# A change to a kernel

A Trainium2 kernel in raw Bass. Each change is traced through the code before it is run; then its result is given, and at the end why.

## The inputs

From the reference program:

~~~python
kernel_name = 'mk_flamingo_gated_d1_seqx_r8_36f369'
~~~

The reference program's inputs, by name, type and shape:

~~~text
x: float32 [16, 256, 128]
ctx_1024: float32 [16, 1601, 128]
g_xattn: float32 [1]
g_ffn: float32 [1]
L0_xattn_wq_w: float32 [128, 128]
L0_xattn_wq_b: float32 [128]
L0_xattn_wk_w: float32 [128, 128]
L0_xattn_wk_b: float32 [128]
L0_xattn_wv_w: float32 [128, 128]
L0_xattn_wv_b: float32 [128]
L0_xattn_dense_w: float32 [128, 128]
L0_xattn_dense_b: float32 [128]
L0_ffn_gate_W: float32 [128, 8]
L0_ffn_W1: float32 [8, 128, 64]
L0_ffn_b1: float32 [8, 64]
L0_ffn_W2: float32 [8, 64, 128]
L0_ffn_b2: float32 [8, 128]
L0_ffn_Ws1: float32 [128, 64]
L0_ffn_bs1: float32 [64]
L0_ffn_Ws2: float32 [64, 128]
L0_ffn_bs2: float32 [128]
L0_ffn_route_scale: float32 []
~~~

## The kernel

This version passes the check below. Parts that the changes do not touch are left out, as marked.

~~~python
from contextlib import ExitStack
import numpy as np
import concourse.bass as bass
from concourse import mybir
BATCH, SEQ, D, CTX, HEADS = 16, 256, 128, 1601, 16
DH = D // HEADS
PAIRS = HEADS // 2
QTILES = SEQ // 128
TILES = BATCH * QTILES
CHUNK = 512
CHUNKS = BATCH * SEQ // CHUNK
EXPERTS, HID = 8, 64
GELU_TILES = EXPERTS * HID // 128
EPS = 1e-5
SCALE = float(DH) ** -0.5
KTILES = (CTX + 127) // 128
KEYS = [min(128, CTX - 128 * t) for t in range(KTILES)]
RUN, RUNS = 512, CTX // 512
REST = CTX - RUN * RUNS
KRUN = [(0, 401), (401, 400), (801, 400), (1201, 400)]
# ... lines 21 to 24 left out
SIDE = 64
# ... lines 26 to 31 left out
GP = PAIRS // 2
STEPS = 2 * BATCH
UNITS = KTILES * GP
SCORE_PAIRS = UNITS // 2
# ... lines 36 to 42 stand in the diff
GROUPS = [(0, RUN), (RUN, RUN), (2 * RUN, CTX - 2 * RUN)]
FIRST_RUNS = [0, 1, 2]
OP_DMAS = 2 * (len(PLACES) + 1)
OUT_DMAS = 3
MAX_DMAS = 8
PART_STORES = 4
Q_STORES = 2 * len(Q_STORED)
# ... lines 50 to 55 stand in the diff
AX = mybir.AxisListType
F32 = mybir.dt.float32
BF16 = mybir.dt.bfloat16
PLAN = (
# ... lines 60 to 65 left out
    before = {"v": [phase - 1] if phase % 2 else [], "k": [phase - 1] if phase % 2 else [],
              "f": list(range(1, phase)), "y": [0] if phase == 1 else [], "c": [0] if phase == 1 else []}
    return sum(PLAN[p].count(letter) for p in before.get(letter, []))
def order(s):
# ... lines 70 to 72 left out
    values = iter(range(2 * (KTILES * s - 1), 2 * (KTILES * (s + 1) - 1)))
# ... lines 74 to 107 left out
        elif letter in "yc":
# ... lines 109 to 115 left out
ORDER = {s: order(s) for s in range(FIRST, LAST + 1)}
# ... lines 117 to 127 left out
    for kind, unit in ORDER[s]:
# ... lines 129 to 138 left out
ORDER[-2], ORDER[-1] = first_maxima()
for s in (0, 1):
    ORDER[s] = [event for event in ORDER[s] if event not in ORDER[-1]]
ORDER[0] = with_more_maxima(0, SUNITS + S_TURN, 4)
ORDER[1] = with_more_maxima(1, 2 * SUNITS + S_TURN + 4, S_AHEAD - S_TURN - 4)
ORDER[0].insert(len(ORDER[0]) // 4, ("A", ("QT", 1, 0)))
ORDER[0].insert(len(ORDER[0]) * 2 // 5, ("A", ("QP", 1, 0)))
# ... lines 146 to 161 stand in the diff
def step_of(unit):
    return next(s for s in ORDER if any(u == unit for _, u in ORDER[s]))
def ring_a():
    at, n = {}, 0
    for kind, unit in PROLOGUE + [event for s in ORDER for event in ORDER[s]]:
        if kind in "AP":
            at[unit] = n
            n += 2 if kind == "P" else 1
    return at
def slots_b():
    slot, free, own, last, held, n = {}, {}, {}, [0] * BB, None, 0
    for kind, unit in [event for s in ORDER for event in ORDER[s]]:
        unit = ("S", unit, 0) if kind == "S" else unit
        if kind in "SBY":
# ... lines 176 to 179 left out
        if kind in "SBZ":
            n += 1
            own[unit] = last[slot[unit]] = n
        if kind == "Z":
            held = None
    return slot, free, own
A_AT = ring_a()
B_SLOT, B_FREE, B_DONE = slots_b()
def a_done(kind, n, i=0):
    return A_AT[kind, n, i] + 1
def score_done(unit):
# ... lines 191 to 196 stand in the diff
    s, i = n // SUNITS, n % SUNITS
    if i >= FULL:
        return s, i - FULL, None, None
    if s == 0:
        return s, i % QTILES, i // QTILES % GP, FIRST_RUNS[i // (GP * QTILES)]
    return s, i // RUNS % QTILES, i // (QTILES * RUNS), i % RUNS
def flamingo_block(nc, x, ctx_t, wq, wk, wv, wd, bq, bk, bv, bd, g_attn, g_ffn,
                   gate_w, w1, ws1, w2, ws2, b1, bs1, b2s, route, ident_in, earlier_in, pick_in, out):
    with ExitStack() as ctx:
        def sb(name, shape, dt=F32):
            return ctx.enter_context(nc.sbuf_tensor(name, shape, dt))
        def sem(name):
            return ctx.enter_context(nc.semaphore(name))
# ... lines 210 to 214 left out
        a_ps = [ctx.enter_context(nc.psum_tensor(f"a_ps{i}", [128, 512], F32)) for i in range(AB)]
        o_ps = ctx.enter_context(nc.psum_tensor("o_ps", [128, 512], F32))
        b_ps = [ctx.enter_context(nc.psum_tensor(f"b_ps{i}", [128, 2, 512], F32)) for i in range(BB)]
        wq_s, wk_s, wv_s, wd_s = (sb(n, [128, 128]) for n in ("wq_s", "wk_s", "wv_s", "wd_s"))
        bq_s, bk_s, gx_s, gf_s, route_s = (sb(n, [128, 1]) for n in ("bq_s", "bk_s", "gx_s", "gf_s", "route_s"))
        one, minus_half = sb("one", [128, 1]), sb("minus_half", [128, 4])
        tgx, tgf = sb("tgx", [128, 1]), sb("tgf", [128, 1])
        bv_s, bd_s = sb("bv_s", [128, 128]), sb("bd_s", [128, 128])
        bv_p, bv_t = sb("bv_p", [128, 128]), sb("bv_t", [128, 128])
        ident, earlier = sb("ident", [128, 128]), sb("earlier", [128, EXPERTS, EXPERTS])
        gate_s, w1_s, ws1_s = sb("gate_s", [128, EXPERTS]), sb("w1_s", [128, EXPERTS * HID]), sb("ws1_s", [128, HID])
        w2_s, ws2_s = sb("w2_s", [128, GELU_TILES, 128]), sb("ws2_s", [HID + EXPERTS + 1, 128])
        b1_s, bs1_s = sb("b1_s", [128, GELU_TILES]), sb("bs1_s", [HID, 1])
        x_s = sb("x_s", [128, TILES, 128])
        norms = ("q", "f")
        stats = {w: sb(f"stats_{w}", [128, 4, 6]) for w in norms}
        mv = {w: sb(f"mv_{w}", [128, 4, 2]) for w in norms}
        eps = {w: sb(f"eps_{w}", [128, 4]) for w in norms}
        rstd = {w: sb(f"rstd_{w}", [128, 4]) for w in norms}
        xn = {w: sb(f"xn_{w}", [128, 4, 128]) for w in norms}
        xn_t = {w: sb(f"xn_t_{w}", [128, CHUNK]) for w in norms}
# ... lines 236 to 252 left out
        score = sb("score", [128, 4, EXPERTS])
        beats, ties = sb("beats", [128, 4, EXPERTS, EXPERTS]), sb("ties", [128, 4, EXPERTS, EXPERTS])
        rank, wsum, winv = sb("rank", [128, 4, EXPERTS]), sb("wsum", [128, 4]), sb("winv", [128, 4])
        g_tok = sb("g_tok", [128, 4, EXPERTS])
        g_all = sb("g_all", [128, GELU_TILES, CHUNK])
        hid = sb("hid", [128, GELU_TILES, CHUNK])
        hid_s = sb("hid_s", [HID + EXPERTS + 1, CHUNK])
        g_t, spare = hid_s[HID:HID + EXPERTS, :], sb("spare", [1, 1])
        y_s = sb("y_s", [128, 4, 128])
# ... lines 262 to 269 left out
        bn_seq, rstd_done, xn_ready = ({w: sem(f"{n}_{w}") for w in norms}
                                       for n in ("bn_seq", "rstd_done", "xn_ready"))
# ... lines 272 to 277 left out
        a_filled, a_taken, b_filled, b_taken, p_used = (sem(n) for n in ("a_filled", "a_taken", "b_filled", "b_taken",
                                                                         "p_used"))
        nm_ready, k_chain, ident_cast = sem("nm_ready"), sem("k_chain"), sem("ident_cast")
        o_copied, o_written, o_in = sem("o_copied"), sem("o_written"), [sem(f"o_in{i}") for i in range(2)]
        den_done, r_written, r_in, attn_done = sem("den_done"), sem("r_written"), sem("r_in"), sem("attn_done")
        gate_seq, g_written, g_in, gated = sem("gate_seq"), sem("g_written"), sem("g_in"), sem("gated")
        out_done = sem("out_done")
        inv_seq, pick_filled, pick_taken = sem("inv_seq"), sem("pick_filled"), sem("pick_taken")
        y_filled, y_done = sem("y_filled"), sem("y_done")
# ... lines 287 to 330 left out
        def move_maxima(engine, s, sides=range(2)):
# ... lines 332 to 338 left out
        def set_ones(engine, buffers):
            engine.wait_ge(row_set, 1)
            for i in buffers:
                for side in range(2):
                    engine.dma_start(k_op[i][SIDE * side + ROWS:SIDE * side + MROWS, :, :],
                                     k_row[:, :].unsqueeze(1).broadcast_to([3, GP, CTX])).then_inc(k_ones[i], 16)
        def split_first_run(engine, chain, i, done, copy):
            engine.wait_ge(a_taken, a_done("K", 0, i))
            k0, n_keys = KRUN_0[i]
            whole, parts = k_t[:, k0:k0 + n_keys], [k_parts[:, part, k0:k0 + n_keys] for part in range(3)]
            copy(parts[0], whole).then_inc(chain, 1)
            engine.wait_ge(chain, done + 1)
            engine.tensor_tensor(whole, whole, parts[0], ALU.subtract).then_inc(chain, 1)
            engine.wait_ge(chain, done + 2)
# ... lines 353 to 358 stand in the diff
            def load(dst, src):
                return sp.dma_start(dst[tuple([slice(None)] * len(src.shape))], src)
            def load_tokens(c0, c1, arrived):
                for c in range(c0, c1):
                    sp.dma_start(x_s[:, 4 * c:4 * c + 4, :], x[:, 4 * c:4 * c + 4, :]).then_inc(arrived, 16)
            def load_first_run(i):
                cols = slice(GROUPS[i][0], sum(GROUPS[i]))
                sp.dma_start(kctx[:, cols], ctx_t[0, :, cols]).then_inc(run_in[i], 16)
# ... lines 367 to 378 left out
            def load_keys(s, cols, arrived):
                b, g = s // 2, s % 2
                kd = k_dram[b % 2].rearrange("n (d p) a c -> (n d) p a c", p=PAIRS)
                for side in range(2):
                    pairs = slice(GP * g + 2 * side, GP * g + 2 * side + 2)
                    for r0, r1 in PLACES:
                        to = slice(SIDE * side + DH * r0, SIDE * side + DH * r1)
# ... lines 386 to 393 left out
            def move_outputs(s):
# ... lines 395 to 406 left out
                for side in range(2):
                    to = slice(64 * side + 32 * h, 64 * side + 32 * h + 32)
# ... lines 409 to 471 left out
            for s in range(FIRST, LAST + 1):
# ... lines 473 to 495 left out
                if s % 4 == 1 and 0 <= (s - 9) // 4 < CHUNKS - 1:
                    c = (s - 9) // 4
                    sp.wait_ge(b_taken, b_done("FY", c, 3))
                    sp.dma_start(out[:, 4 * c:4 * c + 4, :], y_s[:, :, :]).then_inc(out_done, 16)
            for i in (0, 2):
                sp.wait_ge(y_done, i + 2)
                sp.dma_start(out[:, TILES - 4 + i:TILES - 2 + i, :], y_s[:, i:i + 2, :]).then_inc(out_done, 16)
            sp.wait_ge(out_done, 16 * (CHUNKS + 1))
        @block.gpsimd
        def _(pool):
            pool.memset(one[:, :], 1.0).then_inc(ones_set, 1)
            pool.memset(minus_half[:, :], -0.5).then_inc(ones_set, 1)
            def ones(like, rows_of=slice(0, 128)):
# ... lines 509 to 511 left out
                return factor.broadcast_to(list(like.shape))
            def split3(chain, done, whole, parts):
                pool.tensor_tensor(parts[0], whole, ones(whole, slice(0, whole.shape[0])), ALU.mult).then_inc(chain, 1)
                pool.wait_ge(chain, done + 1)
                pool.tensor_tensor(whole, whole, parts[0], ALU.subtract).then_inc(chain, 1)
                pool.wait_ge(chain, done + 2)
                pool.tensor_tensor(parts[1], whole, ones(whole, slice(0, whole.shape[0])), ALU.mult).then_inc(chain, 1)
                pool.wait_ge(chain, done + 3)
                pool.tensor_tensor(parts[2], whole, parts[1], ALU.subtract).then_inc(chain, 1)
# ... lines 521 to 526 stand in the diff
                    pool.wait_ge(a_filled, a_done({"q": "QT", "f": "FT"}[w], c - 1))
                tiles = slice(4 * c, 4 * c + 4)
                pool.tensor_tensor(xn[w][:, :, :], x_s[:, tiles, :], mv[w][:, :, 0:1].broadcast_to([128, 4, 128]),
                                   ALU.subtract).then_inc(xn_seq[w], 1)
                pool.wait_ge(xn_seq[w], c + (w == "f"))
                pool.tensor_tensor(xn[w][:, :, :], xn[w][:, :, :], rstd[w][:, :].unsqueeze(2)
                                   .broadcast_to([128, 4, 128]), ALU.mult).then_inc(xn_ready[w], 1)
            def add_bias(c):
                pool.wait_ge(bias_seq, 4)
                pool.wait_ge(xn_ready["q"], c + 1)
                tiles = slice(4 * c, 4 * c + 4)
                pool.tensor_tensor(x_s[:, tiles, :], x_s[:, tiles, :],
                                   bd_s[:, :].unsqueeze(1).broadcast_to([128, 4, 128]), ALU.add).then_inc(biased, 1)
            def divide(b):
# ... lines 541 to 543 left out
                if b > 0:
                    pool.wait_ge(b_filled, b_done("D", b - 1))
                pool.tensor_tensor(attn[:, :], num[:, :], den_all[:, :], ALU.mult).then_inc(attn_done, 1)
            def apply_gates(c):
                pool.wait_ge(a_taken, a_done("FH", c, 4))
                pool.wait_ge(g_in, 32 * (c + 1))
                pool.tensor_tensor(hid[:, :, :], hid[:, :, :], g_all[:, :, :], ALU.mult).then_inc(gated, 1)
            def split_keys(b, i):
                pool.wait_ge(a_taken, a_done("K", b, i))
                if i == 0:
                    keys_stored(pool, b - 1)
                cols = slice(KRUN[i][0], KRUN[i][0] + KRUN[i][1])
                split3(k_chain, 4 * (len(KRUN) * (b - 1) + i), k_t[:, cols], [k_parts[:, n, cols] for n in range(3)])
            def split_queries(c):
                pool.wait_ge(a_taken, a_done("QP", c))
# ... lines 559 to 564 left out
            pool.memset(hid_s[:, :], 1.0).then_inc(v_ones, 1)
            pool.memset(nm_parts[:, :, :], 0.0).then_inc(v_ones, 1)
            inverse_root("q", 0)
            pool.wait_ge(q_chain, 4)
            for i in (2, 3):
                split_first_run(pool, k_second, i, 4 * (i - 2),
# ... lines 571 to 580 stand in the diff
                    inverse_root("q", (s + 6) // 4)
                    normalise("q", (s + 6) // 4)
                    add_bias((s + 6) // 4)
                if s % 4 == 3 and 0 <= (s - 7) // 4 < CHUNKS - 1:
# ... lines 585 to 597 left out
        def _(act):
            def exponential(unit):
                at, keys = score_done(unit) - 1, KEYS[unit % UNITS // GP]
                act.wait_ge(a_filled, at + 1)
                if unit >= PB:
                    act.wait_ge(p_used, unit + 1 - PB)
                act.activation(probs[0:keys, unit % PB, :], a_ps[at % AB][0:keys, :], ACT.Exp,
                               scale=SCALE).then_inc(a_taken, 1)
            def copy_outputs(s):
                act.wait_ge(p_used, UNITS * (s + 1))
                if s >= 2:
                    act.wait_ge(o_written, 16 * (s - 1))
                act.activation(o_s[s % 2][:, :], o_ps[:, :], ACT.Copy).then_inc(o_copied, 1)
# ... lines 611 to 617 stand in the diff
                    k0, n_keys = key_run(n, i)
                    if i == 0 and n > 0:
                        keys_split(act, n - 1)
                    op = act.activation(k_t[:, k0:k0 + n_keys], bank[:, 0:n_keys], ACT.Identity, bias=bk_s[:, 0:1])
                elif kind == "V":
                    t0, t1 = VRUN[i]
                    if i == 0 and n >= 2:
                        act.wait_ge(p_used, 2 * UNITS * (n - 1))
                    op = act.activation(v_op[n % 2][0:KEYS[t0], t0:t1, :, 0:16],
                                        bank[0:KEYS[t0], 0:128 * (t1 - t0)].rearrange("p (t m c) -> p t m c",
# ... lines 628 to 651 stand in the diff
            act.wait_ge(key_in, 16 * len(keys))
            for kind, unit in PROLOGUE:
                if unit == ("QT", 0, 0):
# ... lines 655 to 659 left out
            act.activation(tgf[:, :], gf_s[:, :], ACT.Tanh).then_inc(tanh_done, 1)
# ... lines 661 to 678 left out
        def _(pe):
            def fold_bias():
                pe.wait_ge(bias_seq, 1)
                pe.transpose(o_ps[:, 0:128], bv_p[:, :], ident[:, :]).then_inc(bias_ps, 1)
                pe.wait_ge(bias_seq, 2)
                pe.matmul(o_ps[:, 0:128], bv_t[:, :], wd_s[:, :], start=True, stop=True).then_inc(bias_ps, 1)
                pe.wait_ge(bias_seq, 3)
            def a_unit(kind, n, i):
                at = A_AT[kind, n, i]
                bank = a_ps[at % AB]
                if at >= AB:
# ... lines 690 to 697 stand in the diff
                    last = pe.matmul(bank[:, :], wq_s[:, :], xn_t["q"][:, :], start=True, stop=True)
                elif kind == "AT":
                    pe.wait_ge(b_taken, b_done("OT", 1))
                    for t in range(QTILES):
# ... lines 702 to 719 stand in the diff
                    else:
                        pe.wait_ge(kctx_in, 16 * n)
                    k0, n_keys = key_run(n, i)
                    last = pe.matmul(bank[:, 0:n_keys], wk_s[:, :], kctx[:, k0:k0 + n_keys], start=True, stop=True)
                else:
                    pe.wait_ge(vctx_in, 16 * (n + 1))
                    for t in range(*VRUN[i]):
                        last = pe.matmul(bank[0:KEYS[t], 128 * (t % 4):128 * (t % 4) + 128],
                                         vctx[:, 128 * t:128 * t + KEYS[t]], wv_s[:, :], start=True, stop=True)
                last.then_inc(a_filled, 1)
            def b_slot(unit):
                if B_FREE[unit] > 0:
                    pe.wait_ge(b_taken, B_FREE[unit])
                return b_ps[B_SLOT[unit]]
            def dense(b):
# ... lines 735 to 737 left out
                else:
                    pe.wait_ge(a_taken, a_done("AT", b))
                for t in range(QTILES):
                    last = pe.matmul(slot[:, 0, 128 * t:128 * t + 128], attn[:, 128 * t:128 * t + 128],
                                     wd_s[:, :], start=True, stop=True)
                last.then_inc(b_filled, 1)
            def turn_outputs(h):
                slot = b_slot(("OT", h, 0))
                pe.wait_ge(o_copied, STEPS - 1 + h)
                for i in range(2 * QTILES):
                    cols = slice(SEQ * (i % 2) + 128 * (i // 2), SEQ * (i % 2) + 128 * (i // 2) + 128)
                    last = pe.transpose(slot[:, 0, 128 * i:128 * i + 128], o_s[h][:, cols], ident[:, :])
                last.then_inc(b_filled, 1)
            def keep_busy(n, bank=b_ps[0][:, 1, :]):
# ... lines 752 to 796 stand in the diff
                    if i == 0:
                        pe.wait_ge(gated, c + 1)
                    y = b_slot(("FY", c, i))[:, 0, 0:128]
                    for m in range(3):
                        pe.matmul(y, hid[:, m, tok], w2_s[:, m, :], start=(m == 0), stop=False)
                else:
                    y = b_ps[B_SLOT["FY", c, i]][:, 0, 0:128]
                    pe.matmul(y, hid[:, 3, tok], w2_s[:, 3, :], start=False, stop=False)
                    pe.matmul(y, hid_s[:, tok], ws2_s[:, :], start=False, stop=True).then_inc(b_filled, 1)
            def row_scores(n):
# ... lines 807 to 818 left out
                for p, to, k0, n_keys in parts:
                    for side in range(2):
                        rows = slice(SIDE * side, SIDE * side + ROWS)
                        last = pe.matmul(slot[:, side, to:to + n_keys], q_op[buf][rows, p, 128 * t:128 * t + 128],
                                         k_op[buf][rows, p, k0:k0 + n_keys], start=True, stop=True)
                last.then_inc(b_filled, 1)
            def score_pair(n):
                s, i, at = n // SCORE_PAIRS, 2 * (n % SCORE_PAIRS), A_AT[n]
# ... lines 827 to 833 left out
                for a in range(2):
                    slot = 2 * (i % GP // 2) + a
                    for side in range(2):
                        rows = slice(SIDE * side, SIDE * side + MROWS)
                        last = pe.matmul(a_ps[(at + side) % AB][0:KEYS[t], SEQ * a:SEQ * a + SEQ],
# ... lines 839 to 842 left out
            def values(n, sides):
                s, t = n // KTILES, n % KTILES
                if sides[0] == 0:
                    if t == 0:
                        pe.wait_ge(a_taken, a_done("V", s // 2, 3))
                        if s > 0:
                            pe.wait_ge(o_copied, s)
                    pe.wait_ge(a_taken, score_done(GP * n + GP - 1))
                cols = slice(SEQ * sides[0], SEQ * (sides[-1] + 1))
                for i in range(GP):
                    j, unit = PAIR_OF[i], GP * n + i
                    last = pe.matmul(o_ps[32 * j:32 * j + 32, cols], v_op[s // 2 % 2][0:KEYS[t], t, GP * (s % 2) + j, :],
                                     probs[0:KEYS[t], unit % PB, cols], start=(t == 0 and sides[0] == 0),
                                     stop=(t == KTILES - 1), skip_group_check=True)
                    if sides[-1] == 1:
                        last.then_inc(p_used, 1)
# ... lines 859 to 866 left out
            for s in range(FIRST, LAST + 1):
# ... lines 868 to 870 left out
                for kind, unit in ORDER[s]:
                    if kind == "P":
                        score_pair(unit)
                    elif kind == "V":
                        values(unit // 2, [unit % 2])
                    elif kind == "W":
                        values(unit, [0, 1])
                    elif kind == "S":
# ... lines 879 to 903 stand in the diff
                dve.wait_ge(fold_in, 16 * len(folds))
                dve.tensor_copy(bv_p[:, :].rearrange("p (s m d) -> p s m d", s=2, d=DH),
                                bv_s[:, :].rearrange("p (m s d) -> p s m d", s=2, d=DH)).then_inc(bias_seq, 1)
                dve.wait_ge(bias_ps, 1)
                dve.tensor_copy(bv_t[:, :], o_ps[:, 0:128]).then_inc(bias_seq, 1)
                dve.wait_ge(bias_ps, 2)
                dve.tensor_tensor(bd_s[:, :], bd_s[:, :], o_ps[:, 0:128], ALU.add).then_inc(bias_seq, 1)
                dve.wait_ge(tanh_done, 2)
# ... lines 912 to 923 stand in the diff
                    last = dve.bn_aggr(mv[w][:, t, :], stats[w][:, t, :])
# ... lines 925 to 935 stand in the diff
            def divide_tokens(h):
                unit = b_ps[B_SLOT["OT", h, 0]][:, 0, :].rearrange("q (i j r) -> q i j r", i=4, r=32)
                dve.wait_ge(b_filled, b_done("OT", h))
                dve.reciprocal(sum_inv[:, :, :], unit[:, :, :, 16]).then_inc(inv_seq, 1)
                dve.wait_ge(inv_seq, h + 1)
                for side in range(2):
                    last = dve.tensor_tensor(attn_tok[:, :, side, h], unit[:, side::2, :, DH * side:DH * side + DH],
# ... lines 943 to 996 stand in the diff
                dve.wait_ge(b_filled, b_done("D", b))
                tiles = slice(2 * b, 2 * b + 2)
                dve.scalar_tensor_tensor(out=x_s[:, tiles, :].rearrange("p t d -> p (t d)"),
                                         in0=b_ps[B_SLOT["D", b, 0]][:, 0, 0:2 * 128], scalar=tgx[:, 0:1],
                                         in1=x_s[:, tiles, :].rearrange("p t d -> p (t d)"),
                                         op0=ALU.mult, op1=ALU.add).then_inc(b_taken, 1)
            def add_ffn(c, i):
                if i == 0 and c > 0:
                    dve.wait_ge(out_done, 16 * c)
                dve.wait_ge(b_filled, b_done("FY", c, i))
                dve.scalar_tensor_tensor(out=y_s[:, i, :], in0=b_ps[B_SLOT["FY", c, i]][:, 0, 0:128],
                                         scalar=tgf[:, 0:1], in1=x_s[:, 4 * c + i, :], op0=ALU.mult,
                                         op1=ALU.add).then_inc(b_taken, 1)
            def maximum(n):
                s, t, p, c = score_run(n)
                slot, done, i = b_ps[B_SLOT["S", n, 0]], b_done("S", n), n % SUNITS
                dve.wait_ge(b_filled, done)
# ... lines 1014 to 1066 left out
            dve.tensor_copy(ident_b[:, :], ident[:, :]).then_inc(ident_cast, 1)
            fold_bias()
            gates = []
            for s in range(FIRST, LAST + 1):
# ... lines 1071 to 1073 left out
                for kind, unit in ORDER[s]:
                    if kind in "SBZ":
                        if s % 2 == 0 and 1 <= s // 2 < BATCH and n == min(9, dense_at[0]):
                            invert_sums(s // 2 - 1)
                        if kind == "S":
                            maximum(unit)
                        elif unit[0] == "OT":
                            divide_tokens(unit[1])
                        elif kind == "B":
# ... lines 1083 to 1093 stand in the diff
                        else:
                            add_ffn(unit[1], unit[2])
                        n += 1
                        if s % 4 == 2 and n == 2 and 1 < (s + 6) // 4 < CHUNKS:
                            dve.wait_ge(x_in[2], 16 * (CHUNKS - 2))
# ... lines 1099 to 1108 stand in the diff
                    statistics("q", 1)
# ... lines 1110 to 1118 stand in the diff
    a = {n: np.asarray(v) for n, v in inputs.items()}
    def column(v):
        return v.reshape(-1, 1)
    def rows(v):
        return np.broadcast_to(v.reshape(1, -1), (128, v.size))
    sdp = np.arange(D).reshape(PAIRS, 2 * DH).T.reshape(-1)
    spd = np.arange(D).reshape(PAIRS, 2, DH).transpose(1, 0, 2).reshape(-1)
    earlier = np.tril(np.ones((EXPERTS, EXPERTS), np.float32), -1)
    pick = np.zeros((EXPERTS, GELU_TILES, 128), np.float32)
# ... lines 1128 to 1156 left out
~~~

## The check

Each version is built for the chip and then run in the instruction-level simulator with its race detector on. The run must end, and the outputs must be finite and agree with the reference within bounds. A version can fail by a data race, a semaphore race, a deadlock, NaN or inf, wrong values, a read of memory that it has not written, or a refusal by the build. The simulator fills memory that was never written with NaN and refuses most reads of bytes that still belong to an earlier tile.

## Change 1, to the kernel above

~~~diff
--- before.py
+++ after.py
@@ -36,7 +36,7 @@
 FULL = GP * QTILES * RUNS
 SUNITS = FULL + QTILES
 S_AHEAD = 10
-BUSY = {"V": 6, "OT": 5, "AT": 4, "FY": 8, "FT": 5}
+BUSY = 6
 S_TURN = 4
 S_ALONE = 12
 FILL = {SUNITS - 1: 4, SUNITS: 0, SUNITS + 1: 0, SUNITS + 2: 0, SUNITS + 3: 4}
@@ -50,6 +50,7 @@
 FIRST, LAST = -2, 4 * CHUNKS + 5
 AB, BB, PB = 3, 2, 8
 GATE_OPS = 12
+FFN_UNITS = GELU_TILES + 1
 DIVIDE_AT = [3, 3]
 ALU = mybir.AluOpType
 ACT = mybir.ActivationFunctionType
@@ -146,16 +147,24 @@
 def last_steps():
     c, b = CHUNKS - 1, BATCH - 1
     during = ORDER[STEPS - 1]
+    during.insert(len(during) * 3 // 32, ("A", ("FT", c, 0)))
+    during.insert(len(during) * 6 // 32, ("A", ("FL", c, 0)))
     during.insert(len(during) // 3, ("B", ("OT", 0, 0)))
-    for i in range(2):
+    for i in range(4):
         for at, half in enumerate("YZ"):
-            during.insert(len(during) * (16 + 6 * i + 3 * at) // 32, (half, ("FY", c - 1, i)))
-    ORDER[STEPS] = [e for e in ORDER[STEPS] if e[0] in "VW"] + [("B", ("OT", 1, 0)), ("A", ("AT", b, 0)),
-                                                               ("B", ("D", b, 0))]
-    ORDER[STEPS] += [(half, ("FY", c - 1, i)) for i in (2, 3) for half in "YZ"]
-    ORDER[STEPS + 1] = [("A", ("FT", c, 0)), ("A", ("FL", c, 0))]
-    ORDER[STEPS + 2] = [("A", ("FH", c, i)) for i in range(GELU_TILES + 1)]
-    ORDER[STEPS + 3] = [("A", ("FG", c, 0))]
+            during.insert(len(during) * (13 + 4 * i + 2 * at) // 32, (half, ("FY", c - 1, i)))
+    first = [("A", ("FH", c, m)) for m in range(GELU_TILES + 1)]
+    second = [("A", ("FH", c, FFN_UNITS + m)) for m in range(GELU_TILES + 1)]
+    spread, grow = ([[("T", (kind, h, m)) for m in range(GELU_TILES)] for h in range(2)] for kind in ("SP", "GR"))
+    shared, added = ([("T", (kind, h, 0)) for h in range(2)] for kind in ("HS", "YA"))
+    ORDER[STEPS] = [e for e in ORDER[STEPS] if e[0] in "VW"] + [("B", ("OT", 1, 0)), first[0], ("A", ("AT", b, 0)),
+                                                               spread[0][0], ("B", ("D", b, 0)), first[1]]
+    ORDER[STEPS] += [spread[0][1], first[2], ("T", ("NT", 1, 0)), spread[0][2], first[3], spread[0][3], first[4],
+                     ("A", ("FG", c, 0))]
+    ORDER[STEPS + 1] = [("A", ("FT", c, 1)), grow[0][0], ("A", ("FL", c, 1))]
+    ORDER[STEPS + 2] = [grow[0][1], second[0], grow[0][2], second[1], shared[0], grow[0][3]] + second[2:]
+    ORDER[STEPS + 3] = [spread[1][0], spread[1][1], grow[1][0], added[0], spread[1][2], grow[1][1], ("A", ("FG", c, 1)),
+                        spread[1][3], grow[1][2], shared[1], grow[1][3], added[1]]
     for s in range(STEPS + 4, LAST + 1):
         ORDER[s] = []
 last_steps()
@@ -191,6 +200,12 @@
     return A_AT[unit // 2] + unit % 2 + 1
 def b_done(kind, n, i=0):
     return B_DONE[kind, n, i]
+def ffn_tiles(c, h):
+    return range(2 * h, 2 * h + 2) if c == CHUNKS - 1 else range(4)
+def tiles_slice(tiles):
+    return slice(tiles[0], tiles[-1] + 1)
+def tokens_of(tiles):
+    return slice(128 * tiles[0], 128 * tiles[-1] + 128)
 def key_run(n, i):
     return KRUN[i] if n else KRUN_0[i]
 def score_run(n):
@@ -353,6 +368,11 @@
             copy(parts[1], whole).then_inc(chain, 1)
             engine.wait_ge(chain, done + 3)
             engine.tensor_tensor(parts[2], whole, parts[1], ALU.subtract).then_inc(chain, 1)
+        def last_gates(m):
+            bank = b_ps[0][:, 1, :] if m % 2 else o_ps
+            return bank[:, SEQ * (m // 2):SEQ * (m // 2) + SEQ]
+        def last_y(t):
+            return b_ps[1][:, 1 - t // 2, 128 * (t % 2):128 * (t % 2) + 128]
         block = ctx.enter_context(nc.Block())
         @block.sync
         def _(sp):
@@ -521,6 +541,11 @@
             def inverse_root(w, c):
                 pool.wait_ge(bn_seq[w], 6 * (c + 1))
                 pool.tensor_tensor(rstd[w][:, :], rstd[w][:, :], minus_half[:, :], ALU.pow).then_inc(rstd_done[w], 1)
+            def last_inverse_root(h):
+                pool.wait_ge(bn_seq["f"], 6 * (CHUNKS - 1) + 4 * (h + 1))
+                tiles = tiles_slice(ffn_tiles(CHUNKS - 1, h))
+                pool.tensor_tensor(rstd["f"][:, tiles], rstd["f"][:, tiles], minus_half[:, tiles],
+                                   ALU.pow).then_inc(rstd_done["f"], 1)
             def normalise(w, c):
                 pool.wait_ge(rstd_done[w], c + 1)
                 if c > 0:
@@ -571,10 +596,11 @@
                                 lambda part, whole: pool.tensor_tensor(part, whole, ones(whole), ALU.mult))
             for s in range(FIRST, LAST + 1):
                 b = s // 2
-                if s % 4 == 1 and 0 <= (s - 5) // 4 < CHUNKS:
+                if s % 4 == 1 and 0 <= (s - 5) // 4 < CHUNKS - 1:
                     inverse_root("f", (s - 5) // 4)
-                    if s < STEPS:
-                        normalise("f", (s - 5) // 4)
+                    normalise("f", (s - 5) // 4)
+                if s in (STEPS - 1, STEPS + 1):
+                    last_inverse_root((s - STEPS + 1) // 2)
                 if s == -1:
                     add_bias(0)
                 if s == -1 or s % 4 == 2 and 1 < (s + 6) // 4 < CHUNKS:
@@ -611,7 +637,7 @@
             def aux_unit(kind, n, i):
                 at = A_AT[kind, n, i]
                 bank = a_ps[at % AB]
-                if kind == "FH" and i == 0:
+                if kind == "FH" and i % FFN_UNITS == 0:
                     act.activation(spare[:, :], one[0:1, :], ACT.Gelu)
                 act.wait_ge(a_filled, at + 1)
                 if kind == "K":
@@ -628,24 +654,34 @@
                                                                                       t=t1 - t0, c=16), ACT.Copy)
                 elif kind == "AT":
                     op = act.activation(attn[:, :], bank[:, 0:SEQ], ACT.Copy)
-                elif kind in ("QT", "FT"):
-                    op = act.activation(xn_t[kind[0].lower()][:, :], bank[:, :], ACT.Copy)
+                elif kind == "QT":
+                    op = act.activation(xn_t["q"][:, :], bank[:, :], ACT.Copy)
+                elif kind == "FT":
+                    cols = tokens_of(ffn_tiles(n, i))
+                    op = act.activation(xn_t["f"][:, cols], bank[:, cols], ACT.Copy)
                 elif kind == "QP":
                     if n > 0:
                         act.wait_ge(q_chain, 4 * n)
                     op = act.activation(q_t[:, :], bank[:, :], ACT.Identity, bias=bq_s[:, 0:1])
                 elif kind == "FL":
-                    op = act.activation(score[:, :, :], bank[:, 0:4 * EXPERTS].rearrange("p (t e) -> p t e", t=4),
+                    tiles = tiles_slice(ffn_tiles(n, i))
+                    op = act.activation(score[:, tiles, :],
+                                        bank[:, 0:4 * EXPERTS].rearrange("p (t e) -> p t e", t=4)[:, tiles, :],
                                         ACT.Exp, scale=-1.0)
                 elif kind == "FG":
                     if n > 0:
                         act.wait_ge(g_written, 16 * n)
-                    op = act.activation(g_t, bank[0:EXPERTS, :], ACT.Copy)
-                elif i < GELU_TILES:
-                    op = act.activation(hid[:, i, :], bank[:, :], ACT.Gelu, bias=b1_s[:, i:i + 1])
+                    cols = tokens_of(ffn_tiles(n, i))
+                    op = act.activation(g_t[:, cols], bank[0:EXPERTS, cols], ACT.Copy)
                 else:
-                    op = act.activation(hid_s[0:HID, :], bank[0:HID, :], ACT.Gelu, bias=bs1_s[:, 0:1])
+                    m, cols = i % FFN_UNITS, tokens_of(ffn_tiles(n, i // FFN_UNITS))
+                    if m < GELU_TILES:
+                        op = act.activation(hid[:, m, cols], bank[:, cols], ACT.Gelu, bias=b1_s[:, m:m + 1])
+                    else:
+                        op = act.activation(hid_s[0:HID, cols], bank[0:HID, cols], ACT.Gelu, bias=bs1_s[:, 0:1])
                 op.then_inc(a_taken, 1)
+                if (kind, n, i) == ("FH", CHUNKS - 1, GELU_TILES):
+                    act.activation(spare[:, :], one[0:1, :], ACT.Exp)
             act.wait_ge(ones_set, 2)
             act.activation(spare[:, :], one[0:1, :], ACT.Exp)
             set_ones(act, range(2))
@@ -690,8 +726,8 @@
                     pe.wait_ge(a_taken, at + 1 - AB)
                 if kind in ("QT", "FT"):
                     w = kind[0].lower()
-                    pe.wait_ge(xn_ready[w], n + 1)
-                    for t in range(4):
+                    pe.wait_ge(xn_ready[w], n + 1 + i)
+                    for t in ffn_tiles(n, i) if w == "f" else range(4):
                         last = pe.transpose(bank[:, 128 * t:128 * t + 128], xn[w][:, t, :], ident[:, :])
                 elif kind == "QP":
                     pe.wait_ge(a_taken, a_done("QT", n))
@@ -702,18 +738,19 @@
                         last = pe.transpose(bank[:, 128 * t:128 * t + 128],
                                             attn_tok[:, t].rearrange("q s h j d -> q (s h j d)"), ident[:, :])
                 elif kind == "FL":
-                    pe.wait_ge(a_taken, a_done("FT", n))
-                    for t in range(4):
+                    pe.wait_ge(a_taken, a_done("FT", n, i))
+                    for t in ffn_tiles(n, i):
                         last = pe.matmul(bank[:, 8 * t:8 * t + 8], xn_t["f"][:, 128 * t:128 * t + 128],
                                          gate_s[:, :], start=True, stop=True)
                 elif kind == "FG":
-                    pe.wait_ge(gate_seq, GATE_OPS * (n + 1))
-                    for t in range(4):
+                    pe.wait_ge(gate_seq, GATE_OPS * (n + i + 1))
+                    for t in ffn_tiles(n, i):
                         last = pe.transpose(bank[0:EXPERTS, 128 * t:128 * t + 128], g_tok[:, t, :], ident[:, :])
                 elif kind == "FH":
-                    w, to = (w1_s[:, 128 * i:128 * i + 128], bank[:, :]) if i < GELU_TILES else \
-                        (ws1_s[:, :], bank[0:HID, :])
-                    last = pe.matmul(to, w, xn_t["f"][:, :], start=True, stop=True)
+                    m, cols = i % FFN_UNITS, tokens_of(ffn_tiles(n, i // FFN_UNITS))
+                    w, to = (w1_s[:, 128 * m:128 * m + 128], bank[:, cols]) if m < GELU_TILES else \
+                        (ws1_s[:, :], bank[0:HID, cols])
+                    last = pe.matmul(to, w, xn_t["f"][:, cols], start=True, stop=True)
                 elif kind == "K":
                     if n == 0:
                         pe.wait_ge(run_in[min(i, 2)], 16)
@@ -752,45 +789,34 @@
                 for _ in range(n):
                     pe.matmul(bank[:, 256:512], ident_b[:, :],
                               ident_b[:, :].unsqueeze(1).broadcast_to([128, 2, 128]), start=True, stop=True)
-            def last_output():
-                c = CHUNKS - 1
-                at = A_AT["FG", c, 0]
-                banks = [o_ps, a_ps[(at + 1) % AB], a_ps[(at + 2) % AB], o_ps]
-                y = [b_ps[i // 2][:, i % 2, 0:128] for i in range(4)]
-                toks = [slice(128 * i, 128 * i + 128) for i in range(4)]
-                def spread(m):
-                    if m in (1, 2):
-                        pe.wait_ge(a_taken, at + m + 1 - AB)
-                    if m == 3:
-                        pe.wait_ge(pick_taken, 1)
-                    for t in range(4):
-                        for e in range(2):
-                            gates = g_tok[:, t, 2 * m + e:2 * m + e + 1].broadcast_to([128, HID])
-                            last = pe.matmul(banks[m][HID * e:HID * e + HID, toks[t]], gates, ident[:, :],
-                                             start=True, stop=True)
-                    last.then_inc(pick_filled, 1)
-                def grow(m):
-                    pe.wait_ge(pick_taken, m + 1)
-                    for i in range(4):
-                        last = pe.matmul(y[i], hid[:, m, toks[i]], w2_s[:, m, :], start=(m == 0),
-                                         stop=(m == GELU_TILES - 1), skip_group_check=True)
-                        if m == GELU_TILES - 1:
-                            last.then_inc(y_filled, 1)
-                pe.wait_ge(gate_seq, GATE_OPS * CHUNKS)
-                pe.wait_ge(o_copied, STEPS)
-                spread(0)
-                spread(1)
-                pe.wait_ge(b_taken, max(B_DONE.values()))
-                grow(0)
-                spread(2)
-                grow(1)
-                a_unit("FG", c, 0)
-                spread(3)
-                grow(2)
-                pe.wait_ge(a_taken, a_done("FG", c))
-                for i in range(4):
-                    pe.matmul(y[i], hid_s[:, toks[i]], ws2_s[:, :], start=False, stop=False, skip_group_check=True)
-                grow(3)
+            def spread_last(h, m):
+                if m == 0:
+                    pe.wait_ge(gate_seq, GATE_OPS * (CHUNKS + h))
+                    pe.wait_ge(o_copied, STEPS)
+                    pe.wait_ge(b_taken, b_done("S", SUNITS * STEPS - 1))
+                if 4 * h + m > 1:
+                    pe.wait_ge(pick_taken, 4 * h + m - 1)
+                for t in ffn_tiles(CHUNKS - 1, h):
+                    for e in range(2):
+                        gates = g_tok[:, t, 2 * m + e:2 * m + e + 1].broadcast_to([128, HID])
+                        cols = slice(128 * (t % 2), 128 * (t % 2) + 128)
+                        last = pe.matmul(last_gates(m)[HID * e:HID * e + HID, cols], gates, ident[:, :],
+                                         start=True, stop=True)
+                last.then_inc(pick_filled, 1)
+            def grow_last(h, m):
+                if h == 1 and m == 0:
+                    pe.wait_ge(b_taken, max(B_DONE.values()))
+                pe.wait_ge(pick_taken, 4 * h + m + 1)
+                for t in ffn_tiles(CHUNKS - 1, h):
+                    last = pe.matmul(last_y(t), hid[:, m, 128 * t:128 * t + 128], w2_s[:, m, :],
+                                     start=(m == 0 and t % 2 == 0), stop=(m == GELU_TILES - 1), skip_group_check=True)
+                    if m == GELU_TILES - 1:
+                        last.then_inc(y_filled, 1)
+            def shared_last(h):
+                pe.wait_ge(a_taken, max(a_done("FG", CHUNKS - 1, h), a_done("FH", CHUNKS - 1, FFN_UNITS * h + GELU_TILES)))
+                for t in ffn_tiles(CHUNKS - 1, h):
+                    pe.matmul(last_y(t), hid_s[:, 128 * t:128 * t + 128], ws2_s[:, :], start=False, stop=False,
+                              skip_group_check=True)
             def ffn_output(c, i, half):
                 tok = slice(128 * i, 128 * i + 128)
                 if half == 0:
@@ -879,25 +905,24 @@
                         row_scores(unit)
                         if s < 0 and unit >= S_ALONE:
                             keep_busy(FILL.get(unit, 1), o_ps)
-                    elif unit == ("FG", CHUNKS - 1, 0):
-                        last_output()
                     elif kind == "A":
                         a_unit(*unit)
-                        if s >= STEPS and unit[0] in BUSY:
-                            keep_busy(BUSY[unit[0]])
+                    elif kind == "T":
+                        if unit[0] == "SP":
+                            spread_last(unit[1], unit[2])
+                        elif unit[0] == "GR":
+                            grow_last(unit[1], unit[2])
+                        elif unit[0] == "HS":
+                            shared_last(unit[1])
                     elif unit[0] == "OT":
                         if unit[1] == 1:
                             pe.wait_ge(b_taken, b_done("D", BATCH - 2))
-                            keep_busy(BUSY["V"])
+                            keep_busy(BUSY)
                         turn_outputs(unit[1])
-                        if unit[1] == 1:
-                            keep_busy(BUSY["OT"])
                     elif kind == "B":
                         dense(unit[1])
                     else:
                         ffn_output(unit[1], unit[2], "YZ".index(kind))
-                        if unit == ("FY", CHUNKS - 2, 3) and kind == "Z":
-                            keep_busy(BUSY["FY"])
         @block.vector
         def _(dve):
             def fold_bias():
@@ -912,12 +937,23 @@
                 dve.wait_ge(bias_seq, 3)
                 dve.tensor_scalar(bd_s[:, :], bd_s[:, :], tgx[:, 0:1], None, ALU.mult).then_inc(bias_seq, 1)
                 dve.wait_ge(bias_seq, 4)
-            def statistics(w, c, tiles=range(4)):
+            def last_statistics(h):
+                c, tiles = CHUNKS - 1, ffn_tiles(CHUNKS - 1, h)
+                done, cols = 6 * c + 4 * h, tiles_slice(tiles)
+                for t in tiles:
+                    dve.bn_stats(stats["f"][:, t, :], x_s[:, 4 * c + t, :]).then_inc(bn_seq["f"], 1)
+                dve.memset(eps["f"][:, cols], EPS)
+                dve.wait_ge(bn_seq["f"], done + 2)
+                for t in tiles:
+                    last = dve.bn_aggr(mv["f"][:, t, :], stats["f"][:, t, :])
+                last.then_inc(bn_seq["f"], 1)
+                dve.wait_ge(bn_seq["f"], done + 3)
+                dve.tensor_tensor(rstd["f"][:, cols], mv["f"][:, cols, 1], eps["f"][:, cols],
+                                  ALU.add).then_inc(bn_seq["f"], 1)
+            def statistics(w, c):
                 seq = lambda k: dve.wait_ge(bn_seq[w], 6 * c + k)
-                for t in tiles:
+                for t in range(4):
                     dve.bn_stats(stats[w][:, t, :], x_s[:, 4 * c + t, :]).then_inc(bn_seq[w], 1)
-                if tiles[-1] < 3:
-                    return
                 seq(4)
                 dve.memset(eps[w][:, :], EPS)
                 for t in range(4):
@@ -925,11 +961,11 @@
                 last.then_inc(bn_seq[w], 1)
                 seq(5)
                 dve.tensor_tensor(rstd[w][:, :], mv[w][:, :, 1], eps[w][:, :], ALU.add).then_inc(bn_seq[w], 1)
-            def normalise_tokens(w, c):
+            def normalise_tokens(w, c, h=0):
                 if c > 0:
                     dve.wait_ge(a_filled, a_done({"q": "QT", "f": "FT"}[w], c - 1))
-                dve.wait_ge(rstd_done[w], c + 1)
-                for t in range(4):
+                dve.wait_ge(rstd_done[w], c + h + 1)
+                for t in ffn_tiles(c, h) if w == "f" else range(4):
                     last = dve.tensor_scalar(xn[w][:, t, :], x_s[:, 4 * c + t, :], mv[w][:, t, 0:1],
                                              rstd[w][:, t:t + 1], ALU.subtract, ALU.mult)
                 last.then_inc(xn_ready[w], 1)
@@ -943,54 +979,56 @@
                                              sum_inv[:, side::2, :].unsqueeze(3).broadcast_to([128, QTILES, GP, DH]),
                                              ALU.mult)
                 last.then_inc(b_taken, 1)
-            def last_output():
-                at = A_AT["FG", CHUNKS - 1, 0]
-                banks = [o_ps, a_ps[(at + 1) % AB], a_ps[(at + 2) % AB], o_ps]
-                for m in range(GELU_TILES):
-                    dve.wait_ge(a_taken, a_done("FH", CHUNKS - 1, m))
-                    dve.wait_ge(pick_filled, m + 1)
-                    dve.tensor_tensor(hid[:, m, :], hid[:, m, :], banks[m][:, :], ALU.mult).then_inc(pick_taken, 1)
-                dve.wait_ge(out_done, 16 * (CHUNKS - 1))
-                for i in range(4):
-                    dve.wait_ge(y_filled, i + 1)
-                    dve.scalar_tensor_tensor(out=y_s[:, i, :], in0=b_ps[i // 2][:, i % 2, 0:128], scalar=tgf[:, 0:1],
-                                             in1=x_s[:, TILES - 4 + i, :], op0=ALU.mult,
+            def gate_last(h, m):
+                dve.wait_ge(a_taken, a_done("FH", CHUNKS - 1, FFN_UNITS * h + m))
+                dve.wait_ge(pick_filled, 4 * h + m + 1)
+                cols = tokens_of(ffn_tiles(CHUNKS - 1, h))
+                dve.tensor_tensor(hid[:, m, cols], hid[:, m, cols], last_gates(m), ALU.mult).then_inc(pick_taken, 1)
+            def add_last(h):
+                if h == 0:
+                    dve.wait_ge(out_done, 16 * (CHUNKS - 1))
+                dve.wait_ge(y_filled, 2 * (h + 1))
+                for t in ffn_tiles(CHUNKS - 1, h):
+                    dve.scalar_tensor_tensor(out=y_s[:, t, :], in0=last_y(t), scalar=tgf[:, 0:1],
+                                             in1=x_s[:, TILES - 4 + t, :], op0=ALU.mult,
                                              op1=ALU.add).then_inc(y_done, 1)
-            def gate(c, k):
+            def gate(c, h, k):
                 if k == 0:
-                    dve.wait_ge(a_taken, a_done("FL", c))
+                    dve.wait_ge(a_taken, a_done("FL", c, h))
                 else:
-                    dve.wait_ge(gate_seq, GATE_OPS * c + k)
-                square = [128, 4, EXPERTS, EXPERTS]
-                other, own = score[:, :, :].unsqueeze(2).broadcast_to(square), \
-                    score[:, :, :].unsqueeze(3).broadcast_to(square)
+                    dve.wait_ge(gate_seq, GATE_OPS * (c + h) + k)
+                some = tiles_slice(ffn_tiles(c, h))
+                n = some.stop - some.start
+                square = [128, n, EXPERTS, EXPERTS]
+                other, own = score[:, some, :].unsqueeze(2).broadcast_to(square), \
+                    score[:, some, :].unsqueeze(3).broadcast_to(square)
                 if k == 0:
-                    op = dve.tensor_scalar(score[:, :, :], score[:, :, :], 1.0, None, ALU.add)
+                    op = dve.tensor_scalar(score[:, some, :], score[:, some, :], 1.0, None, ALU.add)
                 elif k == 1:
-                    op = dve.reciprocal(score[:, :, :], score[:, :, :])
+                    op = dve.reciprocal(score[:, some, :], score[:, some, :])
                 elif k == 2:
-                    op = dve.tensor_scalar(score[:, :, :], score[:, :, :], route_s[:, 0:1], None, ALU.mult)
+                    op = dve.tensor_scalar(score[:, some, :], score[:, some, :], route_s[:, 0:1], None, ALU.mult)
                 elif k == 3:
-                    op = dve.tensor_tensor(beats[:, :, :, :], other, own, ALU.is_gt)
+                    op = dve.tensor_tensor(beats[:, some, :, :], other, own, ALU.is_gt)
                 elif k == 4:
-                    op = dve.tensor_tensor(ties[:, :, :, :], other, own, ALU.is_equal)
+                    op = dve.tensor_tensor(ties[:, some, :, :], other, own, ALU.is_equal)
                 elif k == 5:
-                    op = dve.tensor_tensor(ties[:, :, :, :], ties[:, :, :, :],
+                    op = dve.tensor_tensor(ties[:, some, :, :], ties[:, some, :, :],
                                            earlier[:, :, :].unsqueeze(1).broadcast_to(square), ALU.mult)
                 elif k == 6:
-                    op = dve.tensor_tensor(beats[:, :, :, :], beats[:, :, :, :], ties[:, :, :, :], ALU.add)
+                    op = dve.tensor_tensor(beats[:, some, :, :], beats[:, some, :, :], ties[:, some, :, :], ALU.add)
                 elif k == 7:
-                    op = dve.tensor_reduce(rank[:, :, :], beats[:, :, :, :], AX.X, ALU.add)
+                    op = dve.tensor_reduce(rank[:, some, :], beats[:, some, :, :], AX.X, ALU.add)
                 elif k == 8:
-                    op = dve.scalar_tensor_tensor(out=rank[:, :, :], in0=rank[:, :, :], scalar=1.5,
-                                                  in1=score[:, :, :], op0=ALU.is_lt, op1=ALU.mult)
+                    op = dve.scalar_tensor_tensor(out=rank[:, some, :], in0=rank[:, some, :], scalar=1.5,
+                                                  in1=score[:, some, :], op0=ALU.is_lt, op1=ALU.mult)
                 elif k == 9:
-                    op = dve.tensor_reduce(wsum[:, :], rank[:, :, :], AX.X, ALU.add)
+                    op = dve.tensor_reduce(wsum[:, some], rank[:, some, :], AX.X, ALU.add)
                 elif k == 10:
-                    op = dve.reciprocal(winv[:, :], wsum[:, :])
+                    op = dve.reciprocal(winv[:, some], wsum[:, some])
                 else:
-                    op = dve.tensor_tensor(g_tok[:, :, :], rank[:, :, :], winv[:, :].unsqueeze(2)
-                                           .broadcast_to([128, 4, EXPERTS]), ALU.mult)
+                    op = dve.tensor_tensor(g_tok[:, some, :], rank[:, some, :], winv[:, some].unsqueeze(2)
+                                           .broadcast_to([128, n, EXPERTS]), ALU.mult)
                 op.then_inc(gate_seq, 1)
             def add_dense(b):
                 dve.wait_ge(biased, b // 2 + 1)
@@ -1083,11 +1121,11 @@
                             add_dense(unit[1])
                             if unit[1] == BATCH - 2:
                                 dve.wait_ge(b_taken, b_done("D", unit[1]))
-                                statistics("f", CHUNKS - 1, range(2))
+                                last_statistics(0)
+                                normalise_tokens("f", CHUNKS - 1)
                             elif unit[1] == BATCH - 1:
                                 dve.wait_ge(b_taken, b_done("D", unit[1]))
-                                statistics("f", CHUNKS - 1, range(2, 4))
-                                normalise_tokens("f", CHUNKS - 1)
+                                last_statistics(1)
                             elif s % 4 == 0 and unit[1] >= 1:
                                 dve.wait_ge(b_taken, b_done("D", unit[1]))
                                 statistics("f", unit[1] // 2)
@@ -1099,10 +1137,20 @@
                             statistics("q", (s + 6) // 4)
                         for c, k in gates[:2]:
                             if k >= 0:
-                                gate(c, k)
+                                gate(c, 0, k)
                         gates = gates[2:]
-                    if unit in [("FL", c, 0) for c in range(CHUNKS)]:
+                    if unit in [("FL", c, 0) for c in range(CHUNKS - 1)]:
                         gates = [(unit[1], k) for k in range(-2, GATE_OPS)]
+                    elif kind == "A" and unit[0] == "FL":
+                        for k in range(GATE_OPS):
+                            gate(unit[1], unit[2], k)
+                    elif kind == "T":
+                        if unit[0] == "SP":
+                            gate_last(unit[1], unit[2])
+                        elif unit[0] == "NT":
+                            normalise_tokens("f", CHUNKS - 1, 1)
+                        elif unit[0] == "YA":
+                            add_last(unit[1])
                 if s == -1:
                     dve.wait_ge(const_in, 16 * len(consts))
                     dve.wait_ge(x_in[1], 16)
@@ -1110,9 +1158,8 @@
                 if s >= STEPS - 2:
                     for c, k in gates:
                         if k >= 0:
-                            gate(c, k)
+                            gate(c, 0, k)
                     gates = []
-            last_output()
 def kernel(**inputs):
     import concourse.bacc as bacc
     from concourse.bass_utils import run_bass_kernel_spmd
~~~

### Trace

1. Hunks in the diff's order.
 - `BUSY` becomes 6; `FFN_UNITS` = 5.
 - `last_steps` reorders steps 31 to 35. It adds kind `"T"` events and second-half `FT/FL/FH/FG` units.
 - Tile and column helpers are added: `ffn_tiles`, `tiles_slice`, `tokens_of`.
 - `last_gates` maps to `o_ps` and `b_ps[0]` bank 1. `last_y` maps to `b_ps[1]`.
 - Pool: `last_inverse_root` on `bn_seq["f"]`, `rstd_done["f"]`.
 - ACT: column-sliced `xn_t`, `score`, `g_t`, `hid`, `hid_s`, and an extra Exp to `spare`.
 - PE: sliced units plus `spread_last`, `grow_last`, `shared_last`. The dispatch changes and several `keep_busy` calls go.
 - DVE: `last_statistics`, `normalise_tokens` with `h`, `gate_last`, `add_last`, sliced `gate`, new dispatch.

2. Constants: CHUNKS = 4096/512 = 8, STEPS = 32, LAST = 37, last chunk c = 7, D(14) and D(15) its two batches. Steps up to 35 fit under LAST. `"T"` is not in `"SBY"`, `"SBZ"` or `"AP"`, so neither ring counts it. PE and DVE dispatch it explicitly. The ACT loop is left out, but S and B events already pass through it without work.

3. Statistics counts. Chunks 0..6 leave `bn_seq["f"]` at 42. For h=0, `done` = 42: two `bn_stats` give 44 (wait 44), the aggregate gives 45 (wait 45), and the add gives 46. For h=1, `done` = 46, then 48, 49, 50. Pool waits `6*7 + 4*(h+1)` = 46 and 50. `rstd_done` goes 7, 8, 9 and DVE waits `c + h + 1` = 8 and 9. `xn_ready` goes 8, 9 and `FT` waits `n + 1 + i` = 8 and 9. The counts match.

4. Can DVE hang in `normalise_tokens("f", 7)` right after D(14)? It needs `rstd_done` 8 from Pool's step 31, where `last_inverse_root(0)` comes ahead of `apply_gates(6)`. The printed condition `s % 4 == 0 and unit[1] >= 1` puts D(13) in step 28, hence D(14) in step 30. D(14) already needs Pool's divide for batch 14. Pool's other step-30 work is left out; nothing printed there waits on a later DVE event. The other wait, `a_filled` for FT(6), belongs to the phase where Pool normalises chunk 6 (step 29). No cycle appears.

5. Does rewriting `mv["f"]` and `rstd["f"]` in step 30 race with Pool's `normalise("f", 6)`? That Pool work is in step 29 and ends in `xn_ready["f"]` = 7. PE's FT(6) waits for it, and D(14)'s `b_filled` comes later on PE. The Trainium skill's TensorE page says matmuls complete in program order, so DVE's wait on D(14) covers those reads. Writes to `xn` also wait for FT(6)'s `a_filled`.

6. Chunk 6 against the early FT(7,0) and FL(7,0), at 3/32 and 6/32 of step 31. ACT's write to `xn_t["f"]` follows FT(7,0)'s `a_filled`, safe for any FH(6) before it on PE. Where FH(6) and FG(6) sit is left out in `PLAN`. FY(6,0) previously stood at half of step 31, after a gate DMA round trip and `apply_gates(6)`, so both lie well before that. For `score`, gates of chunk 6 are issued by the end of step 30, and PE cannot pass the `S` units before FL(7,0) without DVE's `b_taken`. The printed lines show no fault; exact placement stays unconfirmed.

7. Gate counts. Chunk 6 ends at 84. FL(7,0) adds 12 to reach 96, waits being `12*(7+0)+k`. FL(7,1) runs from 96 to 108. `FG` waits 96 and 108; `spread_last` waits 96 and 108. DVE runs all 12 at the FL event and waits only on ACT and PE events before it in the order. Slices of two tiles give `square` = [128,2,8,8], and `winv[:, some].unsqueeze(2)` broadcasts to [128,2,8]. Half 1 writes tiles 2..3 of `g_tok`; PE's reads for half 0 are of tiles 0..1.

8. Spread banks. m=0 and m=2 use `o_ps` columns 0..255 and 256..511; m=1 and m=3 use `b_ps[0]` bank 1. Does PE write m=2 while DVE reads m=0 in the same bank? `pick_taken >= 4*h + m - 1` is 1 for m=2, meaning gate 0 is done. For m=3 it is 2. For h=1, m=0 it is 3 (gate 2 out of `o_ps`), and for m=1 it is 4. Each same-bank predecessor is consumed. First use is covered by `o_copied >= 32` for `o_ps` and by the last S's `b_taken` for `b_ps[0]` bank 1. The OT, D and FY units use index 0 only. `keep_busy` is earlier on PE. The PSUM page's collision rule is met.

9. Accumulation in `last_y`. h=0 uses `b_ps[1]` bank 1, h=1 bank 0. At m=0, `start` is true for t=0 (and for t=2 in h=1) only; t=1 has no start. By the Trainium skill's PSUM page, the start clears the whole 2 KiB bank's bits, so t=1 overwrites and m=1 adds for both. No other start touches that bank until the sum is read. The orders are 0,1,2,shared,3 for both halves, stop last. h=1 waits for `max(B_DONE.values())`, so D(15) and earlier readers of bank 0 are finished. `add_last(0)` reads bank 1 while PE writes bank 0: different banks.

10. `hid` and `hid_s`. FY(6,3) Z stands at 27/32 of step 31, all FH(7) in step 32 or later. ACT's overwrite waits for an `a_filled` behind those matmuls on PE. `g_t` also waits `g_written >= 112`. `shared_last` waits for both FG and FH m=4 of its half; row 72 is the earlier memset. `gate_last` waits for the FH unit, and `grow_last` waits `pick_taken >= 4h+m+1`.

11. Order of the tail. Step 32 on DVE: OT(1), gate(0,0), D(15) and statistics, gate(0,1), normalise half 1, gates 2 and 3. PE's SP(0,0) needs only FL(7,0)'s gates, and D(15) needs AT from ACT. Pool reaches step 33 for `bn_seq` 50. Step 35: gates (1,0), (1,1), `add_last(0)` with `y_filled` 2 from step 34, then (1,2) and (1,3), ending with `y_filled` 4. `out_done >= 112` comes from the step-33 store of chunk 6. Final stores wait `y_done` 2 and 4, total 144. Everything has a producer.

12. Operands: Pool touches SBUF only, DVE takes one PSUM input, and PE writes fp32 PSUM at partitions 0 or 64. The added Exp on `spare` has no reader; PE's `a_taken` waits and ACT's `a_filled` waits order it against the Gelu writes there.

13. The riskiest access is the early FT(7,0)/FL(7,0) reuse of chunk-6 buffers; PE order with `a_filled` closes it as far as printed. The bank reuse in the spreads is closed by the `pick_taken` count. No certain fault was found; the forecast is a pass, with the left-out plan as the residual risk.

Verdict before the run: it passes the check (chance of passing: 79 in 100).

### Result

The version passed the check. It also gave the right result on a Trainium2 chip.

## Why change 1 passed

A near version failed with a data race:

~~~text
PsumBankConflict: PSUM bank conflict (core 0): DVE READ(b_ps1) and the earlier PE WRITE(b_ps1) both use PSUM bank 6, partitions 0-31, and nothing orders them: the earlier instruction is PE instruction #8774 and engine DVE is only synchronized with PE instructions through #8773.
Prior Instruction I-19266 :  PE Matmult out=[dt.float32@b_ps1_set+128:[[1024, 128], [1, 128]]] in=[dt.float32@w2_s_set+384:[[512, 128], [1, 128]], dt.float32@hid_set+1920:[[2048, 128], [1, 128]]] start_tensor_calc=False stop_tensor_calc=True tile_size=(128, 128) tile_position=(0, 0)  update:S[y_filled]++1
[cut]
~~~

From that version to this one:

~~~diff
--- before.py
+++ after.py
@@ -988,6 +988,6 @@
                 if h == 0:
                     dve.wait_ge(out_done, 16 * (CHUNKS - 1))
+                dve.wait_ge(y_filled, 2 * (h + 1))
                 for t in ffn_tiles(CHUNKS - 1, h):
-                    dve.wait_ge(y_filled, t + 1)
                     dve.scalar_tensor_tensor(out=y_s[:, t, :], in0=last_y(t), scalar=tgf[:, 0:1],
                                              in1=x_s[:, TILES - 4 + t, :], op0=ALU.mult,
~~~

The easiest place to break is the read of the last outputs. `last_y(t)` packs two tiles of a half into one PSUM bank, and `grow_last` increments `y_filled` once per tile. `add_last` waits once, `dve.wait_ge(y_filled, 2 * (h + 1))`, that is 2 and then 4, before its first read.

The near version waited `t + 1` inside the loop. For t=2 that is 3, reached while the t=3 matmul may still run. The message shows this matmul: `b_ps1_set+128` is `last_y(3)`, `w2_s_set+384` is m=3, and `hid_set+1920` is 3*512+384. DVE was synchronized only through #8773, and the write is #8774. The DVE read is tile 2's: a synchronization through #8773 matches its wait for 3, and tile 3's wait for 4 would cover #8774.

In the first half `gate_last(1, 0)` already waits `pick_filled` 5. PE raises that after `grow_last(0, 3)`, so even the near version was covered there.

The deciding rule is in the message and in the Trainium skill's PSUM page: two engines may not use one bank and quadrant unordered, even at different columns. Matmuls complete in program order, so count 4 covers both tiles. Gate banks are kept apart by `pick_taken >= 4 * h + m - 1`.

The trace in hindsight. The forecast was right. One clause of step 11 is false: `SP(0,0)` does not need only FL(7,0)'s gates, since `spread_last` at m=0 also waits for `o_copied` and `b_taken`, as step 8 says. Those waits have earlier producers, so the forecast is unharmed.

Steps 8 and 9 closed real risks: bank reuse in the spreads, and one start per shared bank. Step 9 compared banks only across halves ("different banks"). Step 11 recounted `y_filled` 2 and 4 for liveness alone. Neither asked whether DVE reads tile 2 while PE writes tile 3 in the same bank, the hazard the near version met. Step 13 named another access as riskiest.

Steps 4, 5, 6 and 10 rested partly on left-out placement of D(14), FT(6), FH(6), FG(6) and `apply_gates(6)`. The pass settles these doubts for the checker; the chip run shows a right result but proves no ordering.

To carry over. When a change packs several output tiles into one PSUM bank and quadrant, check that the reader has waited for the last matmul into that bank, not only the matmul of the tile it reads, or that the later matmuls wait for the reader.
